# A change to a kernel

A Trainium2 kernel in raw Bass. Each change is traced through the code before it is run; then its result is given, and at the end why.

## The reference

~~~python
import numpy as np
import jax
import jax.numpy as jnp
def _softmax(x, axis=-1):
    return jax.nn.softmax(x, axis=axis)
def _gelu(x):
    return jax.nn.gelu(x, approximate=True)
def _silu(x):
    return jax.nn.silu(x)
def _sigmoid(x):
    return jax.nn.sigmoid(x)
def _layernorm(x, axis=-1, eps=1e-05):
    m = jnp.mean(x, axis=axis, keepdims=True)
    v = jnp.var(x, axis=axis, keepdims=True)
    return (x - m) / jnp.sqrt(v + eps)
def _scatter_add(tgt, idx, src, axis=0):
    return tgt.at[idx].add(src)
def _segment_sum(src, seg, n):
    return jax.ops.segment_sum(src, seg, n)
kernel_name = 'mk_rec_standalone_d1_rec_r8_3430cf'
def setup_inputs(seed: int=0):
    np.random.seed(seed)
    _w = jnp.asarray
    def _rec_inputs():
        import jax
        import jax.numpy as jnp
        _rk = jax.random.key(seed)
        r_state = -0.000928989 + 1.00043 * jax.random.normal(jax.random.fold_in(_rk, 1), (1024, 256), jnp.float32)
        r_token = jax.random.randint(jax.random.fold_in(_rk, 2), (1024,), 49, 31986, jnp.int32)
        return (r_state, r_token)
    r_state, r_token = _rec_inputs()
    def _L0_rec_setup():
        import jax, jax.numpy as jnp
        import numpy as np
        VOCAB = 4000
        HIDDEN = 256
        NLAYERS = 6
        BATCH = 512
        key = jax.random.key(seed)
        k1, k2, k3, k4 = jax.random.split(key, 4)
        state = jax.random.normal(k1, (BATCH, HIDDEN), dtype=jnp.float32)
        token = jax.random.randint(k2, (BATCH,), 0, VOCAB, dtype=jnp.int32)
        ih = jax.random.normal(k3, (NLAYERS, VOCAB, HIDDEN), dtype=jnp.float32) * 0.02
        hh = jax.random.normal(k4, (NLAYERS, HIDDEN, HIDDEN), dtype=jnp.float32) * 0.02
        return {'state': state, 'token': token, 'ih': ih, 'hh': hh}
    _L0_rec_all = _L0_rec_setup()
    _L0_rec_in = {k: v for k, v in _L0_rec_all.items() if k in ('ih', 'hh')}
    del _L0_rec_all
    return {'r_state': r_state, 'r_token': r_token, 'L0_rec_ih': _L0_rec_in['ih'], 'L0_rec_hh': _L0_rec_in['hh']}
def reference(r_state, r_token, L0_rec_ih, L0_rec_hh):
    import jax
    import jax.numpy as jnp
    def _L0_rec_ref(state, token, ih, hh):
        import jax, jax.numpy as jnp
        import numpy as np
        VOCAB = 4000
        HIDDEN = 256
        NLAYERS = 6
        BATCH = 512
        n_layers = ih.shape[0]
        for i in range(n_layers):
            gate = ih[i][token]
            state = jnp.tanh(state + jnp.matmul(state, hh[i]) * gate)
        return state
    y = _L0_rec_ref(r_state, r_token, L0_rec_ih, L0_rec_hh)
    return y
_drawn_inputs = setup_inputs
def setup_inputs(seed=0):
    import zlib
    import numpy as np
    out = dict(_drawn_inputs(seed))
    spreads = {}
    factors = {'L0_rec_ih': 3.854, 'L0_rec_hh': 3.835}
    for name, (base, spread) in spreads.items():
        noise = np.random.default_rng([zlib.crc32(name.encode()), seed]).standard_normal(out[name].shape)
        drawn = base * np.exp(spread * noise) if base else spread * noise
        out[name] = jnp.asarray(drawn.astype(out[name].dtype))
    for name, factor in factors.items():
        out[name] = (out[name] * factor).astype(out[name].dtype)
    return out
~~~

## The kernel

This version passes the check below. Lines that stand in the diff are not repeated here, as marked.

~~~python
import concourse.bass as bass
from concourse import mybir
from contextlib import ExitStack
P = 128
BATCH = 1024
HIDDEN = 256
LAYERS = 6
VOCAB = 4000
KC = HIDDEN // P
QUARTERS = 4
QB = BATCH // QUARTERS
TILES = BATCH // P
TPQ = TILES // QUARTERS
PART_LAYERS = [6]
PARTS = len(PART_LAYERS)
FIRST_LAYER = [sum(PART_LAYERS[:h]) for h in range(PARTS)]
# ... lines 17 to 41 stand in the diff
    w_v = hh.rearrange("l (c p) n -> l p c n", p=P)
    with ExitStack() as ctx:
        def sb(name, shape, dt):
            return ctx.enter_context(nc.sbuf_tensor(name, shape, dt))
        def sem(name):
            return ctx.enter_context(nc.semaphore(name))
        def quarter_sems(name):
            return [sem(f"{name}{q}") for q in range(QUARTERS)]
        def unit_sems(name):
            return [sem(f"{name}{u}") for u in range(UNITS)]
        tok = sb("tok", [P, TILES], i32)
# ... lines 53 to 59 stand in the diff
        w = sb("w", [P, LAYERS, KC, HIDDEN], f32)
        wr = sb("wr", [P, LAYERS, KC, 2, HIDDEN], f32r)
        s = sb("s", [P, KC, BATCH], f32)
        sh = sb("sh", [P, 2, KC, BATCH], f32r)
        sl = sb("sl", [P, 2, KC, BATCH], f32r)
        pre = sb("pre", [P, KC, BATCH], f32)
        gate_t = sb("gate_t", [P, 2, UNITS, HB], f32)
        gp = sb("gp", [P, QUARTERS, TPQ, HIDDEN], f32)
        ident = sb("ident", [P, P], f32)
        prod_bank = [ctx.enter_context(nc.psum_tensor(f"prod{u}", [P, HB], f32)) for u in range(UNITS)]
        turned_bank = [ctx.enter_context(nc.psum_tensor(f"turned{u}", [P, HB], f32)) for u in range(UNITS)]
        prod = [bank.rearrange("p (t n) -> p t n", t=TPQ) for bank in prod_bank]
        turned = [bank.rearrange("p (c b) -> p c b", c=KC) for bank in turned_bank]
        spread = [bank[:, :] for bank in turned_bank[1:1 + PIECES]]
        end_bank = [prod_bank[UNITS - 1][:, 0:QB], prod_bank[0][:, 0:QB]]
        gated_end = gp[:, 0].rearrange("p t n -> p (t n)")
        tok_in = sem("tok_in")
        row_in = sem("row_in")
        spread_ready = sem("spread_ready")
        state_in = quarter_sems("state_in")
        w_in = [sem(f"w_in{l}") for l in range(LAYERS)]
        gate_in = [sem(f"gate_in{t}") for t in range(TILES)]
        ident_zero = sem("ident_zero")
# ... lines 83 to 90 stand in the diff
        wh_ready = sem("wh_ready")
        wl_ready = sem("wl_ready")
        prod_ready = quarter_sems("prod_ready")
        gated = quarter_sems("gated")
        turn_ready = quarter_sems("turn_ready")
        pre_ready = quarter_sems("pre_ready")
        sh_ready = quarter_sems("sh_ready")
        s_ready = quarter_sems("s_ready")
        sl_ready = quarter_sems("sl_ready")
        gates_turned = unit_sems("gates_turned")
        gates_copied = unit_sems("gates_copied")
        unit_prod = unit_sems("unit_prod")
        unit_gated = unit_sems("unit_gated")
        unit_pre = unit_sems("unit_pre")
        unit_sh = unit_sems("unit_sh")
        unit_s = unit_sems("unit_s")
        unit_sl = unit_sems("unit_sl")
        end_prod = sem("end_prod")
        end_gated = sem("end_gated")
        end_pre = sem("end_pre")
        end_s = sem("end_s")
        out_done = sem("out_done")
        def done(n):
            return n // QUARTERS + 1
        def wide_done(l):
            return l - WIDE + 1
        def of_quarter(x, q):
            return x[:, :, q * QB:(q + 1) * QB]
        def of_unit(x, h, c):
            return x[:, c, h * HB:(h + 1) * HB]
        def end_half(x, i):
# ... lines 122 to 130 stand in the diff
            return spread[i].unsqueeze(1).to_broadcast([P, count, PIECE * HIDDEN])
        with nc.Block() as block:
            @block.sync
            def _(sp):
                def load_state(q):
                    sp.dma_start(of_quarter(s, q), state_v[q]).then_inc(state_in[q], 16)
                def load_weights(l):
                    sp.dma_start(w[:, l], w_v[l]).then_inc(w_in[l], 16)
                sp.dma_start(tok[:, :], token).then_inc(tok_in, 16)
                load_state(0)
                load_state(1)
                sp.wait_ge(state_in[0], 16)
                load_state(2)
                sp.wait_ge(w_in[0], 16)
                load_state(3)
                sp.wait_ge(state_in[1], 16)
                load_weights(1)
                sp.wait_ge(state_in[2], 16)
                load_weights(2)
                sp.wait_ge(state_in[3], 16)
                load_weights(3)
                for l in range(4, LAYERS):
                    sp.wait_ge(w_in[l - 3], 16)
                    load_weights(l)
                def store(u, columns):
                    h, c = divmod(u, KC)
                    sp.dma_start(out_v[h, c, :, columns], of_unit(s, h, c)[:, columns]).then_inc(out_done, 16)
                for u in [0, 1]:
                    sp.wait_ge(unit_s[u], wide_done(LAYERS - 1))
                    store(u, slice(0, HB))
                sp.wait_ge(unit_s[UNITS - 1], wide_done(LAYERS - 1))
                store(UNITS - 1, slice(0, QB))
                sp.wait_ge(unit_s[UNITS - 2], wide_done(LAYERS - 1))
                store(UNITS - 2, slice(0, HB))
                sp.wait_ge(end_s, 1)
                store(UNITS - 1, slice(QB, HB))
                sp.wait_ge(out_done, 16 * (UNITS + 1))
# ... lines 168 to 194 stand in the diff
                        bounds_check=last_fetched, oob_is_err=False,
                    ).then_inc(gate_in[t], 16)
                def low_state(q):
                    l = WIDE - 1
                    pool.wait_ge(s_ready[q], WIDE)
                    nc.gpsimd.tensor_tensor(of_quarter(sl[:, l % 2], q), of_quarter(s, q),
                                            of_quarter(sh[:, l % 2], q).bitcast(f32), ALU.subtract).then_inc(sl_ready[q], 1)
                def wide_low_state(l, h, c):
                    u = h * KC + c
                    pool.wait_ge(unit_s[u], wide_done(l))
# ... lines 205 to 231 stand in the diff
            @block.scalar
            def _(act):
                act.dma_start(last_row[:, :, :], last_row_v).then_inc(row_in, 16)
                act.dma_start(w[:, 0], w_v[0]).then_inc(w_in[0], 16)
                def fill(i, t, count):
                    act.wait_ge(spread_ready, i + 1)
                    nc.scalar.copy(filled(i, t, count), filling(i, count)).then_inc(filled_act, 1)
# ... lines 239 to 249 stand in the diff
                    act.wait_ge(gates_turned[u], wide_done(l))
                    if l > WIDE + 1:
                        act.wait_ge(unit_gated[u], wide_done(l - 2))
                    nc.scalar.copy(gate_t[:, l % 2, u], turned_bank[u][:, :]).then_inc(gates_copied[u], 1)
                def wide_tanh(l, h, c):
                    u = h * KC + c
                    act.wait_ge(unit_pre[u], wide_done(l))
# ... lines 257 to 282 stand in the diff
                    copy_gates(l + 1, 0, 0)
                    copy_gates(l + 1, 0, 1)
                    wide_tanh(l, 1, 1)
                    copy_gates(l + 1, 1, 0)
                    copy_gates(l + 1, 1, 1)
                wide_tanh(LAYERS - 1, 0, 0)
                wide_tanh(LAYERS - 1, 0, 1)
                act.wait_ge(unit_pre[UNITS - 1], wide_done(LAYERS - 1))
                nc.scalar.activation(end_half(s, 0), end_half(pre, 0), ACT.Tanh).then_inc(unit_s[UNITS - 1], 1)
                wide_tanh(LAYERS - 1, 1, 0)
                act.wait_ge(end_pre, 1)
# ... lines 294 to 323 stand in the diff
                def gating(n):
                    q = n % QUARTERS
                    dve.wait_ge(prod_ready[q], done(n))
                    for t in range(q * TPQ, (q + 1) * TPQ):
                        if t in EARLY_TILES:
                            dve.wait_ge(patched, t + 1)
                        else:
                            dve.wait_ge(gate_in[t], 16)
                    nc.vector.tensor_tensor(gp[:, q], prod[q][:, :, :], gates_of(n, 0, TPQ), ALU.mult).then_inc(gated[q], 1)
                def sum_up(n):
# ... lines 334 to 339 stand in the diff
                    dve.wait_ge(gates_copied[u], wide_done(l))
                    nc.vector.tensor_tensor(prod_bank[u][:, :], prod_bank[u][:, :], gate_t[:, l % 2, u], ALU.mult).then_inc(unit_gated[u], 1)
                def wide_sum(l, h, c):
# ... lines 343 to 373 stand in the diff
                            for c in range(KC):
                                wide_gating(l, h, c)
                                wide_sum(l, h, c)
                l, u = LAYERS - 1, UNITS - 2
                dve.wait_ge(unit_prod[u], wide_done(l))
                dve.wait_ge(gates_copied[u], wide_done(l))
                nc.vector.tensor_tensor(gated_end, prod_bank[u][:, :], gate_t[:, l % 2, u], ALU.mult).then_inc(unit_gated[u], 1)
                u = UNITS - 1
                dve.wait_ge(gates_copied[u], wide_done(l))
                dve.wait_ge(unit_prod[u], wide_done(l))
                nc.vector.tensor_tensor(end_bank[0], end_bank[0], gate_t[:, l % 2, u, 0:QB], ALU.mult).then_inc(unit_gated[u], 1)
                dve.wait_ge(unit_gated[u], wide_done(l))
                nc.vector.tensor_tensor(end_half(pre, 0), end_bank[0], end_half(s, 0), ALU.add).then_inc(unit_pre[u], 1)
                dve.wait_ge(end_prod, 1)
                nc.vector.tensor_tensor(end_bank[1], end_bank[1], gate_t[:, l % 2, u, QB:HB], ALU.mult).then_inc(end_gated, 1)
                dve.wait_ge(end_gated, 1)
                nc.vector.tensor_tensor(end_half(pre, 1), end_bank[1], end_half(s, 1), ALU.add).then_inc(end_pre, 1)
            @block.tensor
            def _(pe):
                def plain(n):
                    l, q = divmod(n, QUARTERS)
                    pe.wait_ge(w_in[l], 16)
                    if l == 0:
                        pe.wait_ge(state_in[q], 16)
                    else:
                        pe.wait_ge(s_ready[q], l)
                    for t in range(TPQ):
                        for c in range(KC):
                            last = nc.tensor.matmul(prod[q][:, t, :], of_quarter(s, q)[:, c, t * P:(t + 1) * P], w[:, l, c, :],
                                                    start=c == 0, stop=c == KC - 1)
                    last.then_inc(prod_ready[q], 1)
                def turn(n):
                    q = n % QUARTERS
                    pe.wait_ge(gated[q], done(n))
                    for t in range(TPQ):
                        for c in range(KC):
                            last = nc.tensor.transpose(turned[q][:, c, t * P:(t + 1) * P],
                                                       gp[:, q, t, c * P:(c + 1) * P], ident[:, :])
# ... lines 412 to 424 stand in the diff
                        pe.wait_ge(gates_copied[u], wide_done(l - 1))
                    for t in range(TPH):
                        column = l * HIDDEN + c * P
                        last = nc.tensor.transpose(turned_bank[u][:, t * P:(t + 1) * P],
# ... lines 429 to 448 stand in the diff
                    for k in range(KC):
                        if l > WIDE:
                            pe.wait_ge(unit_sl[h * KC + k], wide_done(l - 1))
                        last = nc.tensor.matmul(bank, wr[:, l, k, 0, c * P:(c + 1) * P],
# ... lines 453 to 458 stand in the diff
                pe.wait_ge(row_in, 16)
                for i in range(PIECES):
                    columns = spread[i].rearrange("p (l m c) -> p l c m", l=PIECE, m=P)
                    for l in range(PIECE):
                        for c in range(KC):
                            last = nc.tensor.transpose(columns[:, l, c], last_row[:, i * PIECE + l, c:c + 1].to_broadcast([P, P]),
                                                       ident[:, :])
# ... lines 466 to 498 stand in the diff
                    for h in range(HALVES):
                        for c in range(KC):
                            wide_product(l, h, c)
                l = LAYERS - 1
                for h in range(HALVES):
                    for c in range(KC):
                        turn_gates(l, h, c)
# ... lines 506 to 514 stand in the diff
    from concourse import mybir as _mybir
    from concourse.bass_utils import run_bass_kernel_spmd as _run
    ih = _np.asarray(L0_rec_ih).transpose(1, 0, 2)
    arrays = {
        "state_t": _np.ascontiguousarray(_np.asarray(r_state).T),
        "token": _np.ascontiguousarray(_np.asarray(r_token).reshape(TILES, P).T),
        "hh": _np.ascontiguousarray(_np.asarray(L0_rec_hh)),
    }
    for h, l in enumerate(FIRST_LAYER):
        arrays[f"gates{h}"] = _np.ascontiguousarray(ih[:, l:l + PART_LAYERS[h]]).reshape(VOCAB, -1)
    nc = _bacc.Bacc("TRN2", target_bir_lowering=False, num_devices=1)
    dram = {n: nc.dram_tensor(f"{n}_dram", a.shape, _mybir.dt.from_np(a.dtype), kind="ExternalInput").ap() for n, a in arrays.items()}
    out_t = nc.dram_tensor("out_t_dram", (HIDDEN, BATCH), _mybir.dt.float32, kind="ExternalOutput").ap()
    recurrent_cells(nc, dram["state_t"], dram["token"], [dram[f"gates{h}"] for h in range(PARTS)], dram["hh"], out_t)
    r = _run(nc, [{f"{n}_dram": a for n, a in arrays.items()}], core_ids=[0])
    return _np.ascontiguousarray(r.results[0]["out_t_dram"].T)
~~~

## The check

Each version is built for the chip and then run in the instruction-level simulator with its race detector on. The run must end, and the outputs must be finite and agree with the reference within bounds. A version can fail by a data race, a semaphore race, a deadlock, NaN or inf, wrong values, a read of memory that it has not written, or a refusal by the build. The simulator fills memory that was never written with NaN and refuses most reads of bytes that still belong to an earlier tile.

## Change 1, to the kernel above

~~~diff
--- before.py
+++ after.py
@@ -17,25 +17,21 @@
 HALVES = 2
 HB = BATCH // HALVES
 TPH = TILES // HALVES
-WIDE = 2
+WIDE = 1
 STEPS = WIDE * QUARTERS
 UNITS = HALVES * KC
 WARM_UP = 6
-EARLY_TILES = [0, 1, 2]
+EARLY_TILES = [0, 1]
 PIECE = 2
 PIECES = LAYERS // PIECE
-HALF = LAYERS // 2 * HIDDEN
-EARLY, REST = slice(0, HALF), slice(HALF, 2 * HALF)
-DVE_FILLS = [(0, 3, 1), (0, 4, 2), (0, 6, 2)]
-ACT_FILLS = [(1, 3, 1), (2, 3, 1), (1, 4, 2), (2, 4, 2), (1, 6, 2), (2, 6, 2), (2, 0, 3)]
-REST_BEHIND = 5
-ROUND_BEHIND = {1: 2, 2: 3, 3: 4}
+DVE_FILLS = [(0, 2, 1), (0, 3, 1), (0, 4, 2), (0, 6, 2)]
+ACT_FILLS = [(1, 2, 1), (2, 2, 1), (1, 3, 1), (2, 3, 1), (1, 4, 2), (2, 4, 2), (1, 6, 2), (2, 6, 2)]
+DVE_LOW = [0, 1]
 def recurrent_cells(nc, state_t, token, gate_rows, hh, out_t):
     f32, f32r = mybir.dt.float32, mybir.dt.float32r
     i32, u32 = mybir.dt.int32, mybir.dt.uint32
     ALU, ACT = mybir.AluOpType, mybir.ActivationFunctionType
     table = gate_rows[0]
-    half_table = table.rearrange("v (h n) -> (v h) n", n=HALF)
     last_row_v = table[VOCAB - 1, :].rearrange("(l p c) -> p l c", l=LAYERS, p=P)
     state_v = state_t.rearrange("(c p) (q b) -> q p c b", p=P, q=QUARTERS)
     out_v = out_t.rearrange("(c p) (h b) -> h c p b", p=P, h=HALVES)
@@ -53,7 +49,6 @@
         tok_held = sb("tok_held", [P, TILES], f32)
         wrap = sb("wrap", [P, TILES], f32)
         row_of = sb("row_of", [P, TILES], i32)
-        half_of = sb("half_of", [P, TILES], i32)
         is_last = sb("is_last", [P, len(EARLY_TILES)], i32)
         last_row = sb("last_row", [P, LAYERS, KC], f32)
         gate = sb("gate", [P, TILES, LAYERS * HIDDEN], f32)
@@ -83,8 +78,6 @@
         ident_ready = sem("ident_ready")
         index_step = sem("index_step")
         rows_ready = sem("rows_ready")
-        halves_ready = sem("halves_ready")
-        early_in = [sem(f"early_in{t}") for t in EARLY_TILES]
         patched = sem("patched")
         filled_dve = sem("filled_dve")
         filled_act = sem("filled_act")
@@ -122,9 +115,6 @@
             return of_unit(x, HALVES - 1, KC - 1)[:, i * QB:(i + 1) * QB]
         def fills_of(t, fills):
             return max(i + 1 for i, (_, first, count) in enumerate(fills) if first <= t < first + count)
-        def act_fills_of(t):
-            count = fills_of(t, ACT_FILLS)
-            return count + 1 if count > REST_BEHIND else count
         def filled(i, t, count):
             return gate[:, t:t + count, i * PIECE * HIDDEN:(i + 1) * PIECE * HIDDEN]
         def filling(i, count):
@@ -168,27 +158,13 @@
             @block.gpsimd
             def _(pool):
                 last_fetched = nc.gpsimd.to_reg(VOCAB - 2)
-                last_half_fetched = nc.gpsimd.to_reg(2 * (VOCAB - 2))
-                nc.gpsimd.memset(ident[:, :], 0.0).then_inc(ident_zero, 1)
                 pool.wait_ge(ident_zero, 1)
                 nc.gpsimd.affine_select(out=ident[:, :], in_=ident[:, :], compare_op=ALU.not_equal, fill=1.0,
                                         base=0, pattern=[[-1, P]], channel_multiplier=1).then_inc(ident_ready, 1)
-                def gather_early(t):
-                    nc.gpsimd.indirect_dma_start(
-                        gate[:, t, EARLY], None, half_table,
-                        bass.IndirectOffsetOnAxis(half_of[:, t:t + 1].bitcast(u32), 0),
-                        bounds_check=last_half_fetched, oob_is_err=False,
-                    ).then_inc(early_in[t], 16)
-                def gather_rest(t):
-                    pool.wait_ge(filled_act, act_fills_of(t))
-                    nc.gpsimd.indirect_dma_start(
-                        gate[:, t, REST], None, half_table,
-                        bass.IndirectOffsetOnAxis(half_of[:, t:t + 1].bitcast(u32), 0),
-                        element_offset=HALF, bounds_check=last_half_fetched, oob_is_err=False,
-                    ).then_inc(gate_in[t], 16)
                 def gather(t):
-                    pool.wait_ge(filled_dve, fills_of(t, DVE_FILLS))
-                    pool.wait_ge(filled_act, act_fills_of(t))
+                    if t not in EARLY_TILES:
+                        pool.wait_ge(filled_dve, fills_of(t, DVE_FILLS))
+                        pool.wait_ge(filled_act, fills_of(t, ACT_FILLS))
                     nc.gpsimd.indirect_dma_start(
                         gate[:, t], None, table,
                         bass.IndirectOffsetOnAxis(row_of[:, t:t + 1].bitcast(u32), 0),
@@ -205,27 +181,22 @@
                     nc.gpsimd.tensor_tensor(of_unit(sl[:, l % 2], h, c), of_unit(s, h, c),
                                             of_unit(sh[:, l % 2], h, c).bitcast(f32), ALU.subtract).then_inc(unit_sl[u], 1)
                 def low_weights(l):
-                    pool.wait_ge(wh_ready, l - 1)
+                    pool.wait_ge(wh_ready, wide_done(l))
                     nc.gpsimd.tensor_tensor(wr[:, l, :, 1], w[:, l], wr[:, l, :, 0].bitcast(f32), ALU.subtract).then_inc(wl_ready, 1)
-                pool.wait_ge(halves_ready, 1)
-                for t in EARLY_TILES:
-                    gather_early(t)
                 pool.wait_ge(rows_ready, 1)
-                for t in range(len(EARLY_TILES), TILES):
+                for t in range(TILES):
                     gather(t)
-                for t in EARLY_TILES:
-                    gather_rest(t)
-                for l in range(WIDE, LAYERS - 1):
+                for l in range(WIDE, WIDE + 3):
                     low_weights(l)
-                low_state(0)
-                low_state(1)
-                low_weights(LAYERS - 1)
-                low_state(2)
-                low_state(3)
+                for q in range(QUARTERS):
+                    if q not in DVE_LOW:
+                        low_state(q)
                 for l in range(WIDE, LAYERS - 1):
                     for h in range(HALVES):
                         for c in range(KC):
                             wide_low_state(l, h, c)
+                    if WIDE + 3 <= l + 2 < LAYERS:
+                        low_weights(l + 2)
                 u = UNITS - 2
                 pool.wait_ge(unit_gated[u], wide_done(LAYERS - 1))
                 nc.gpsimd.tensor_tensor(of_unit(pre, 1, 0), gated_end, of_unit(s, 1, 0), ALU.add).then_inc(unit_pre[u], 1)
@@ -239,11 +210,11 @@
                 def round_weights(l):
                     act.wait_ge(w_in[l], 16)
                     nc.scalar.copy(wr[:, l, :, 0], w[:, l]).then_inc(wh_ready, 1)
-                def tanh(n):
-                    l, q = divmod(n, QUARTERS)
-                    act.wait_ge(pre_ready[q], done(n))
-                    if l == WIDE - 1:
-                        nc.scalar.activation(of_quarter(sh[:, l % 2], q), of_quarter(pre, q), ACT.Tanh).then_inc(sh_ready[q], 1)
+                def tanh_rounded(q):
+                    act.wait_ge(pre_ready[q], WIDE)
+                    nc.scalar.activation(of_quarter(sh[:, (WIDE - 1) % 2], q), of_quarter(pre, q), ACT.Tanh).then_inc(sh_ready[q], 1)
+                def tanh(q):
+                    act.wait_ge(pre_ready[q], WIDE)
                     nc.scalar.activation(of_quarter(s, q), of_quarter(pre, q), ACT.Tanh).then_inc(s_ready[q], 1)
                 def copy_gates(l, h, c):
                     u = h * KC + c
@@ -257,26 +228,34 @@
                     if l < LAYERS - 1:
                         nc.scalar.activation(of_unit(sh[:, l % 2], h, c), of_unit(pre, h, c), ACT.Tanh).then_inc(unit_sh[u], 1)
                     nc.scalar.activation(of_unit(s, h, c), of_unit(pre, h, c), ACT.Tanh).then_inc(unit_s[u], 1)
-                early = slice(0, len(EARLY_TILES))
-                for i, t, count in ACT_FILLS[:REST_BEHIND]:
+                for i, t, count in ACT_FILLS:
                     fill(i, t, count)
-                nc.scalar.copy(gate[:, early, HALF:HALF + HIDDEN],
-                               spread[1][:, HIDDEN:2 * HIDDEN].unsqueeze(1).to_broadcast([P, len(EARLY_TILES), HIDDEN]),
-                               ).then_inc(filled_act, 1)
-                for i, t, count in ACT_FILLS[REST_BEHIND:]:
-                    fill(i, t, count)
-                for n in range(STEPS - 2):
-                    tanh(n)
-                    if n in ROUND_BEHIND:
-                        round_weights(ROUND_BEHIND[n])
-                copy_gates(WIDE, 0, 0)
-                copy_gates(WIDE, 0, 1)
-                round_weights(LAYERS - 1)
-                tanh(STEPS - 2)
-                tanh(STEPS - 1)
-                copy_gates(WIDE, 1, 0)
-                copy_gates(WIDE, 1, 1)
-                for l in range(WIDE, LAYERS - 1):
+                tanh_rounded(0)
+                tanh(0)
+                round_weights(1)
+                copy_gates(1, 0, 0)
+                tanh_rounded(1)
+                tanh(1)
+                round_weights(2)
+                round_weights(3)
+                tanh_rounded(2)
+                copy_gates(1, 0, 1)
+                tanh(2)
+                copy_gates(1, 1, 0)
+                tanh_rounded(3)
+                tanh(3)
+                copy_gates(1, 1, 1)
+                wide_tanh(1, 0, 0)
+                wide_tanh(1, 0, 1)
+                copy_gates(2, 0, 0)
+                copy_gates(2, 0, 1)
+                wide_tanh(1, 1, 0)
+                wide_tanh(1, 1, 1)
+                copy_gates(2, 1, 0)
+                copy_gates(2, 1, 1)
+                round_weights(4)
+                round_weights(5)
+                for l in range(2, LAYERS - 1):
                     wide_tanh(l, 0, 0)
                     wide_tanh(l, 0, 1)
                     wide_tanh(l, 1, 0)
@@ -294,30 +273,24 @@
                 nc.scalar.activation(end_half(s, 1), end_half(pre, 1), ACT.Tanh).then_inc(end_s, 1)
             @block.vector
             def _(dve):
+                nc.vector.memset(ident[:, :], 0.0).then_inc(ident_zero, 1)
                 dve.wait_ge(tok_in, 16)
                 nc.vector.tensor_scalar(tok_held[:, :], tok[:, :], -float(VOCAB), float(VOCAB - 1), ALU.max, ALU.min).then_inc(index_step, 1)
                 dve.wait_ge(index_step, 1)
-                nc.vector.tensor_scalar(wrap[:, :], tok_held[:, :], 0.0, 2.0 * VOCAB, ALU.is_lt, ALU.mult).then_inc(index_step, 1)
+                nc.vector.tensor_scalar(wrap[:, :], tok_held[:, :], 0.0, float(VOCAB), ALU.is_lt, ALU.mult).then_inc(index_step, 1)
                 dve.wait_ge(index_step, 2)
-                nc.vector.scalar_tensor_tensor(half_of[:, :], tok_held[:, :], 2.0, wrap[:, :], ALU.mult, ALU.add).then_inc(halves_ready, 1)
-                dve.wait_ge(halves_ready, 1)
-                nc.vector.tensor_scalar(row_of[:, :], half_of[:, :], 0.5, None, ALU.mult).then_inc(rows_ready, 1)
+                nc.vector.tensor_tensor(row_of[:, :], tok_held[:, :], wrap[:, :], ALU.add).then_inc(rows_ready, 1)
                 dve.wait_ge(rows_ready, 1)
                 nc.vector.tensor_scalar(is_last[:, :], row_of[:, 0:len(EARLY_TILES)], VOCAB - 1.5, None, ALU.is_gt).then_inc(index_step, 1)
                 def fill(i, t, count):
                     dve.wait_ge(spread_ready, i + 1)
                     nc.vector.tensor_copy(filled(i, t, count), filling(i, count)).then_inc(filled_dve, 1)
-                def patch(t):
-                    dve.wait_ge(early_in[t], 16)
-                    nc.vector.copy_predicated(gate[:, t, 0:PIECE * HIDDEN], is_last[:, t:t + 1].to_broadcast([P, PIECE * HIDDEN]),
-                                              spread[0]).then_inc(patched, 1)
-                def patch_rest():
-                    dve.wait_ge(filled_act, REST_BEHIND + 1)
-                    early = slice(0, len(EARLY_TILES))
-                    nc.vector.copy_predicated(gate[:, early, PIECE * HIDDEN:HALF],
-                                              is_last[:, :].unsqueeze(2).to_broadcast([P, len(EARLY_TILES), HIDDEN]),
-                                              spread[1][:, 0:HIDDEN].unsqueeze(1).to_broadcast([P, len(EARLY_TILES), HIDDEN]),
-                                              ).then_inc(patched, 1)
+                def patch(i, t, count):
+                    for early in range(t, t + count):
+                        dve.wait_ge(gate_in[early], 16)
+                    nc.vector.copy_predicated(filled(i, t, count),
+                                              is_last[:, t:t + count].unsqueeze(2).to_broadcast([P, count, PIECE * HIDDEN]),
+                                              filling(i, count)).then_inc(patched, 1)
                 def gates_of(n, first, count):
                     l, q = divmod(n, QUARTERS)
                     return gate[:, q * TPQ + first:q * TPQ + first + count, l * HIDDEN:(l + 1) * HIDDEN]
@@ -334,6 +307,10 @@
                     q = n % QUARTERS
                     dve.wait_ge(turn_ready[q], done(n))
                     nc.vector.tensor_tensor(of_quarter(pre, q), turned[q][:, :, :], of_quarter(s, q), ALU.add).then_inc(pre_ready[q], 1)
+                def low_state(q):
+                    dve.wait_ge(s_ready[q], WIDE)
+                    nc.vector.tensor_tensor(of_quarter(sl[:, (WIDE - 1) % 2], q), of_quarter(s, q),
+                                            of_quarter(sh[:, (WIDE - 1) % 2], q).bitcast(f32), ALU.subtract).then_inc(sl_ready[q], 1)
                 def wide_gating(l, h, c):
                     u = h * KC + c
                     dve.wait_ge(unit_prod[u], wide_done(l))
@@ -343,31 +320,25 @@
                     u = h * KC + c
                     dve.wait_ge(unit_gated[u], wide_done(l))
                     nc.vector.tensor_tensor(of_unit(pre, h, c), prod_bank[u][:, :], of_unit(s, h, c), ALU.add).then_inc(unit_pre[u], 1)
-                for i, t, count in DVE_FILLS[:2]:
+                for i, t, count in DVE_FILLS[:3]:
                     fill(i, t, count)
                 dve.wait_ge(index_step, 3)
-                patch(0)
-                for i, t, count in DVE_FILLS[2:]:
+                patch(0, 0, 1)
+                for i, t, count in DVE_FILLS[3:]:
                     fill(i, t, count)
-                patch(1)
+                patch(0, 1, 1)
                 gating(0)
-                patch(2)
+                patch(1, 0, len(EARLY_TILES))
                 sum_up(0)
                 gating(1)
-                patch_rest()
+                patch(2, 0, len(EARLY_TILES))
                 sum_up(1)
                 gating(2)
+                low_state(0)
                 sum_up(2)
-                gating(4)
+                low_state(1)
                 gating(3)
                 sum_up(3)
-                sum_up(4)
-                gating(5)
-                sum_up(5)
-                gating(6)
-                gating(7)
-                sum_up(6)
-                sum_up(7)
                 for l in range(WIDE, LAYERS):
                     for h in range(HALVES):
                         if (l, h) != (LAYERS - 1, HALVES - 1):
@@ -412,13 +383,12 @@
                     last.then_inc(turn_ready[q], 1)
                 def turn_gates(l, h, c):
                     u = h * KC + c
-                    pe.wait_ge(gated[2 * h], 1)
-                    pe.wait_ge(gated[2 * h + 1], 1)
-                    if h == 0 and l < LAYERS // 2:
-                        pe.wait_ge(patched, len(EARLY_TILES) + 1)
-                    elif h == 0:
-                        for t in EARLY_TILES:
-                            pe.wait_ge(gate_in[t], 16)
+                    if l == WIDE:
+                        for t in range(h * TPH, (h + 1) * TPH):
+                            if t not in EARLY_TILES:
+                                pe.wait_ge(gate_in[t], 16)
+                    if h == 0:
+                        pe.wait_ge(patched, len(EARLY_TILES) + l // PIECE)
                     if l == WIDE:
                         pe.wait_ge(pre_ready[u], WIDE)
                     else:
@@ -429,20 +399,31 @@
                                                    gate[:, h * TPH + t, column:column + P], ident[:, :])
                     last.then_inc(gates_turned[u], 1)
                 def wide_product(l, h, c):
-                    u = h * KC + c
-                    product(l, h, c, prod_bank[u][:, :], slice(0, HB), unit_prod[u])
-                def product(l, h, c, bank, tokens, ready):
-                    pe.wait_ge(wl_ready, l - 1)
+                    high_product(l, h, c)
+                    low_product(l, h, c)
+                def high_product(l, h, c):
+                    u = h * KC + c
+                    rounded(l, h, c, prod_bank[u][:, :], slice(0, HB))
+                    low_of_weights(l, h, c, prod_bank[u][:, :], slice(0, HB))
+                def low_product(l, h, c):
+                    u = h * KC + c
+                    low_of_state(l, h, c, prod_bank[u][:, :], slice(0, HB), unit_prod[u])
+                def rounded(l, h, c, bank, tokens):
                     for k in range(KC):
                         if l == WIDE:
                             pe.wait_ge(sh_ready[2 * h + k], 1)
                         else:
                             pe.wait_ge(unit_sh[h * KC + k], wide_done(l - 1))
-                    for half in range(2):
-                        for k in range(KC):
-                            nc.tensor.matmul(bank, wr[:, l, k, half, c * P:(c + 1) * P],
-                                             of_unit(sh[:, (l - 1) % 2], h, k)[:, tokens],
-                                             start=half == 0 and k == 0, stop=False, skip_group_check=True)
+                    pe.wait_ge(wh_ready, wide_done(l))
+                    for k in range(KC):
+                        nc.tensor.matmul(bank, wr[:, l, k, 0, c * P:(c + 1) * P], of_unit(sh[:, (l - 1) % 2], h, k)[:, tokens],
+                                         start=k == 0, stop=False, skip_group_check=True)
+                def low_of_weights(l, h, c, bank, tokens):
+                    pe.wait_ge(wl_ready, wide_done(l))
+                    for k in range(KC):
+                        nc.tensor.matmul(bank, wr[:, l, k, 1, c * P:(c + 1) * P], of_unit(sh[:, (l - 1) % 2], h, k)[:, tokens],
+                                         start=False, stop=False, skip_group_check=True)
+                def low_of_state(l, h, c, bank, tokens, ready):
                     if l == WIDE:
                         pe.wait_ge(sl_ready[2 * h], 1)
                         pe.wait_ge(sl_ready[2 * h + 1], 1)
@@ -453,6 +434,12 @@
                                                 of_unit(sl[:, (l - 1) % 2], h, k)[:, tokens],
                                                 start=False, stop=k == KC - 1, skip_group_check=True)
                     last.then_inc(ready, 1)
+                def end_product(i, ready):
+                    l, h, c = LAYERS - 1, HALVES - 1, KC - 1
+                    tokens = slice(i * QB, (i + 1) * QB)
+                    rounded(l, h, c, end_bank[i], tokens)
+                    low_of_weights(l, h, c, end_bank[i], tokens)
+                    low_of_state(l, h, c, end_bank[i], tokens, ready)
                 pe.wait_ge(ident_ready, 1)
                 for _ in range(WARM_UP):
                     nc.tensor.transpose(turned[0][:, 0, 0:P], ident[:, :], ident[:, :])
@@ -466,33 +453,43 @@
                     last.then_inc(spread_ready, 1)
                 plain(0)
                 plain(1)
+                turn(0)
                 plain(2)
-                turn(0)
-                plain(3)
+                turn_gates(1, 0, 0)
                 pe.wait_ge(filled_dve, len(DVE_FILLS))
                 pe.wait_ge(patched, len(EARLY_TILES))
                 turn(1)
-                plain(4)
+                plain(3)
+                turn_gates(1, 0, 1)
+                turn_gates(2, 0, 0)
+                pe.wait_ge(filled_act, len(ACT_FILLS) - 1)
                 pe.wait_ge(patched, len(EARLY_TILES) + 1)
                 turn(2)
-                plain(5)
-                pe.wait_ge(filled_act, len(ACT_FILLS) + 1)
+                rounded(1, 0, 0, prod_bank[0][:, :], slice(0, HB))
+                rounded(1, 0, 1, prod_bank[1][:, :], slice(0, HB))
+                low_of_weights(1, 0, 0, prod_bank[0][:, :], slice(0, HB))
+                low_of_weights(1, 0, 1, prod_bank[1][:, :], slice(0, HB))
+                turn_gates(1, 1, 0)
+                pe.wait_ge(filled_act, len(ACT_FILLS))
+                pe.wait_ge(patched, len(EARLY_TILES) + 2)
                 turn(3)
-                turn(4)
-                plain(6)
-                turn(5)
-                turn_gates(WIDE, 0, 0)
-                plain(7)
-                turn_gates(WIDE, 0, 1)
-                turn(6)
-                turn(7)
-                wide_product(WIDE, 0, 0)
-                wide_product(WIDE, 0, 1)
-                turn_gates(WIDE, 1, 0)
-                turn_gates(WIDE, 1, 1)
-                wide_product(WIDE, 1, 0)
-                wide_product(WIDE, 1, 1)
-                for l in range(WIDE + 1, LAYERS - 1):
+                low_product(1, 0, 0)
+                low_product(1, 0, 1)
+                turn_gates(1, 1, 1)
+                turn_gates(2, 0, 1)
+                high_product(1, 1, 0)
+                high_product(1, 1, 1)
+                low_product(1, 1, 0)
+                low_product(1, 1, 1)
+                turn_gates(2, 1, 0)
+                turn_gates(2, 1, 1)
+                wide_product(2, 0, 0)
+                wide_product(2, 0, 1)
+                high_product(2, 1, 0)
+                high_product(2, 1, 1)
+                low_product(2, 1, 0)
+                low_product(2, 1, 1)
+                for l in range(3, LAYERS - 1):
                     for h in range(HALVES):
                         for c in range(KC):
                             turn_gates(l, h, c)
@@ -506,9 +503,9 @@
                 wide_product(l, 0, 0)
                 wide_product(l, 0, 1)
                 wide_product(l, 1, 0)
-                product(l, 1, 1, end_bank[0], slice(0, QB), unit_prod[UNITS - 1])
+                end_product(0, unit_prod[UNITS - 1])
                 pe.wait_ge(unit_pre[0], wide_done(l))
-                product(l, 1, 1, end_bank[1], slice(QB, HB), end_prod)
+                end_product(1, end_prod)
 def kernel(r_state, r_token, L0_rec_ih, L0_rec_hh):
     import numpy as _np
     import concourse.bacc as _bacc
~~~

### Trace

1. The hunks, in order.
- Constants: `WIDE` 2→1 (`STEPS` 4, `wide_done(l)` = l), `EARLY_TILES` [0, 1], four `DVE_FILLS`, eight `ACT_FILLS`, `DVE_LOW`.
- `half_table`, `half_of`, `halves_ready`, `early_in`, `act_fills_of` removed.
- Pool: the `ident` memset leaves, whole-row gathers of tiles 0..7, `low_weights` and `low_state` reordered.
- ACT: `tanh` split from `tanh_rounded`, explicit order for layers 0 and 1.
- DVE: `ident` memset, new `row_of`, `patch(i, t, count)`, `low_state`, new order.
- PE: new `turn_gates` waits, `product` split in three, `end_product`, new order.

2. Banks. `HB` = 512 fp32, so each of the eight PSUM tensors is one bank. `spread[i]` = `turned_bank[1+i]`. `spread_ready` counts 1, 2, 3.

3. Indices. `row_of = tok_held + wrap`, `wrap` = 4000 only for negatives. Tokens in 49..31985 clamp to at most 3999; those exceed `last_fetched` = 3998 and are skipped. `is_last` compares with 3998.5. An int32 output from fp32 inputs is a conversion on SBUF. `ident`: DVE memset increments `ident_zero`, Pool waits for 1.

4. Fills. DVE writes piece 0 of tiles 2, 3, 4-5, 6-7; ACT writes pieces 1 and 2 of the same. `gather(2)` waits `filled_dve` 1, `filled_act` 2; `gather(4)` 3 and 6; `gather(7)` 4 and 8. Every skipped row of tiles 2 to 7 is prefilled. Tiles 0 and 1 are patched: `patched` 1 = (piece 0, tile 0), 2 = (piece 0, tile 1), 3 = piece 1, 4 = piece 2. `gating(0)` waits t+1 = 1, 2. `turn_gates(l, 0, c)` waits `2 + l // 2`: layer 1→2, layers 2-3→3, layers 4-5→4, matching the pieces. `patch(1, 0, 2)` writes columns 512..1023 of `gate`, disjoint from the columns 256..383 that `turn_gates(1,0,0)` reads.

5. Are the spread banks released before PE overwrites them? `turn(1)` follows `filled_dve` 4 and `patched` 2. `turn(2)` follows `filled_act` 7 (last piece 1 fill is index 6) and `patched` 3. `turn(3)` follows `filled_act` 8 and `patched` 4. All three close.

6. Do ACT and DVE read one spread bank together? ACT fills read banks of `spread[1]` and `spread[2]`; DVE `patch(1, ..)` and `patch(2, ..)` read them too. The Trainium skill, PSUM — Partial Sum Buffer, states that two engines on one bank and quadrant collide, reads against reads included. The removed `patch_rest` carried `dve.wait_ge(filled_act, REST_BEHIND + 1)`; the new `patch` waits only for `gate_in[0]`, `gate_in[1]`, and the early gathers have no fill wait. DVE's earlier waits before `patch(1, 0, 2)`: `tok_in`, `rows_ready`, `spread_ready` 1, `index_step`, `gate_in[0..1]`, `prod_ready[0]`, `patched`. `plain(0)` waits for `w_in[0]` and `state_in[0]`, none tied to `filled_act`. `prod_ready[0]` does order the read after PE's spread transposes, since matmuls complete in order. But nothing orders DVE's read of `turned_bank[2]` against ACT's fills 1, 3, 5, 7 of that bank. In the old code that wait (6 of the ACT count) covered all piece 1 reads, indices 1, 3, 5 and the extra copy at 6, exactly this pair. The pair is now unordered.

7. `patch(2, 0, 2)` reads `turned_bank[3]`. It follows `gating(1)`, which waits `gate_in[3]`, hence `filled_act` 4 only, and `sum_up(0)`, `prod_ready[1]`. Fills 6 and 8 read the same bank, unordered with it: a second ACT-read against DVE-read pair.

8. Deadlock in PE's early order? `turn_gates(1,0,0)` needs `gate_in[2,3]`, `patched` 2, `pre_ready[0]`; DVE reaches `sum_up(0)` after `turn(0)`. `turn_gates(1,0,1)` needs `pre_ready[1]`: `sum_up(1)` after `turn(1)`, with `patch(2)` needing only gates. `turn_gates(2,0,0)` needs `patched` 3 and `gates_copied[0]` 1: ACT passes `tanh(0)`, `round_weights(1)`, `copy_gates(1,0,0)`. `turn(2)` needs `gated[2]`: `gating(2)` follows `sum_up(1)` and `plain(2)`. Met.

9. Next: `rounded(1,0,·)` needs `sh_ready[0,1]`, `wh_ready` 1; `low_of_weights` needs `wl_ready` 1, Pool after eight gathers, whose `filled_dve` 4 comes before `gating(0)`. `turn_gates(1,1,0)` needs `pre_ready[2]`: DVE `low_state(0)` (`s_ready[0]`), `sum_up(2)`. `turn(3)` needs `gating(3)` after `low_state(1)` and `tanh(1)`. `low_product(1,0,·)` needs `sl_ready[0,1]` from DVE. `turn_gates(2,0,1)` needs `copy_gates(1,0,1)`, after `tanh_rounded(2)`. `high_product(1,1,·)` needs `sh_ready[3]`, after `copy_gates(1,1,0)`, already turned. Pool's `low_weights(3)` needs `wh_ready` 3, which precedes `tanh(2)`. No cycle.

10. Later weights. `low_weights(l + 2)` runs for l = 2, 3 (condition 4 <= l+2 < 6), giving `wl_ready` 4, 5, after the layer 2 and layer 3 low states. `round_weights(4)`, `(5)` sit before ACT's loop from layer 2. Counts equal `wide_done(l)`. `copy_gates(2,0,0)` is before `wide_tanh(1,1,0)`; its turn was issued early. Consistent.

11. Prod banks. `rounded(1,0,0)` starts a group in `prod_bank[0]` after `sh_ready[0]`, which descends from `gating(0)`; bank 1 after `sh_ready[1]`; banks 2, 3 after `sh_ready[2,3]`. The interleaved groups sit in different banks, and the transposes between write `turned` banks. In `rounded(1,0,0)` both `sh` quarters of half 0 are waited for.

12. DVE `low_state(q)` reads `sh` after `s_ready[q]`, an ACT increment later than `tanh_rounded(q)`; the Trainium skill, PSUM — Partial Sum Buffer, gives ScalarE a strict FIFO queue. `tanh(q)` overwrites `s` after `pre_ready[q]`, which descends from `plain(q)` and `sum_up(q)`. DVE now writes `f32r` `sl`; the Trainium skill does not say whether VectorE may output float32r, so a refusal stays a small possibility.

13. `gate_t` slot l % 2: layer 1 slot 1, layer 2 slot 0, `l > WIDE + 1` makes layer 3 wait `unit_gated` 1. `sl` slot 0 from layer 0 is rewritten at layer 2 after `unit_s[u]` 2. For u = 0 that descends from PE's layer 2 product, issued after every layer 1 product. Closed. `wide_tanh(1,0,0)` overwrites `s` read by DVE `low_state(0,1)`, which precede `wide_sum` through `sl_ready` and `unit_prod`. `wide_tanh(1,1,·)` follows Pool's `low_state(2,3)` by the same chain.

14. Removed waits `gated[2h]`, `gated[2h+1]` in `turn_gates` are replaced by direct `gate_in` waits at l = 1 and `patched` for the early tiles; later layers follow in PE order. `turn_gates(2,0,0)` reads tiles 2, 3, waited at layer 1.

15. Early gathers leave skipped rows unwritten until `copy_predicated`, which replaces exactly those rows; the removed `gather_early` had the same form, and `gating(0)` reads after `patched` 2.

16. Weighing. Values, counts and liveness close. The open faults are steps 6 and 7: unordered ScalarE and VectorE reads of one PSUM bank, the first through the loss of the `filled_act` wait. In time the ACT fills probably end before `patch(1, 0, 2)`, which sits behind a gather and `plain(0)`, so a detector counting only writes or actual overlap would stay silent. A detector that treats the bank by ordering reports it on every schedule. The forecast is a PSUM bank conflict at `patch(1, 0, 2)` on `turned_bank[2]`, with a pass as the main alternative.

Verdict before the run: it fails with a data race (chance of passing: 42 in 100).

### Result

The version failed with a data race.

~~~text
PsumBankConflict: PSUM bank conflict (core 0): DVE READ(turned2) and the earlier Activation READ(turned2) both use PSUM bank 6, partitions 0-31, and nothing orders them: the earlier instruction is Activation instruction #9 and engine DVE is only synchronized with Activation instructions through #0.
Prior Instruction I-174 : ACT TensorCopy wait:S[spread_ready]>=2 out=[dt.float32@gate_set+9728:[[12288, 128], [1536, 2], [1, 512]]] in=[dt.float32@turned2_set:[[512, 128], [0, 2], [1, 512]]]  update:S[filled_act]++1
Current Instruction I-343 : DVE CopyPredicated wait:S[gate_in1]>=16 out=[dt.float32@gate_set+512:[[12288, 128], [1536, 2], [1, 512]]] in=[dt.int32@is_last_set:[[2, 128], [1, 2], [0, 512]], dt.float32@turned2_set:[[512, 128], [0, 2], [1, 512]]]  update:S[patched]++1
~~~

## Trying a fix

Step 6 found this fault: I-343 is `patch(1, 0, 2)`, and I-174 is the `ACT_FILLS` entry `(1, 6, 2)`, since 9728 = 6 * 1536 + 512. That fill raises `filled_act` to 7. Step 7's pair on `turned3` needs 8; both waits are supplied.

~~~diff
--- before.py
+++ after.py
@@ -329,7 +329,9 @@
                 patch(0, 1, 1)
                 gating(0)
+                dve.wait_ge(filled_act, len(ACT_FILLS) - 1)
                 patch(1, 0, len(EARLY_TILES))
                 sum_up(0)
                 gating(1)
+                dve.wait_ge(filled_act, len(ACT_FILLS))
                 patch(2, 0, len(EARLY_TILES))
                 sum_up(1)
~~~

Count 7 covers all piece 1 fills and count 8 all piece 2 fills, so both `copy_predicated` reads follow the ACT reads of their banks. The ACT fills wait only for `spread_ready`, which needs of DVE only its `ident` memset, ahead of both new waits, so no cycle arises. Piece 0 is read by DVE alone. The remaining risk is a second fault hidden in the new order of layers 1 and 2, whose bank handovers appear closed. Chance of passing: 85 in 100.

The patched version passed the check.

The run confirms that with the waits for `filled_act` 7 and 8 the reported pair is closed, which takes only the 7, and that the check finds nothing hidden behind it; the patched version was not run on a chip. The patch cures the fault. It gives up only the freedom of DVE to pass ACT's fills, so `sum_up(0)` and `sum_up(1)` are held behind them too. No version with only the first wait was run, so the need for the second rests on step 7's reading of the code.

## Why change 1 failed

The rule comes from the message and from the page that step 6 names: two engines may not use one bank and quadrant at once, reads against reads included. In the passing kernel `patch_rest` waited for `filled_act` 6, which came after ACT's last read of `spread[1]`; the rewritten `patch` has no such wait.

By that page, overlapping reads on a chip raise `PSUM_COLLISION` and return wrong data; whether these two overlap in time was not run.

The trace in hindsight. Step 6 decided it: it named the lost `filled_act` wait, the bank `turned_bank[2]` and `patch(1, 0, 2)`, as the message does. The result settles the doubt of step 16: the detector reports an unordered read against a read. It settles step 12's doubt for the build, which accepted DVE writing `f32r` `sl`. Step 7's second pair, `patch(2, 0, 2)` against fills 6 and 8, was not reported, but the patched version closes it with `filled_act` 8.

To carry over. When a helper that reads PSUM is rewritten, list the waits of the removed version and check each bank that ScalarE and VectorE both read: where both use the same 32-partition quadrant of the bank, every read by one engine must be ordered against every read by the other, even though neither writes.
